# A change to a kernel

A Trainium2 kernel in raw Bass. Each change is traced through the code before it is run; then its result is given, and at the end why.

## The inputs

From the reference program:

~~~python
kernel_name = 'mk_prb_d2_jaxref_r8_3534d8'
~~~

The reference program's inputs, by name, type and shape:

~~~text
L0_attn_inputs: float32 [8, 1024, 128]
L0_attn_key_param_tokens: float32 [512, 128]
L0_attn_value_param_tokens: float32 [512, 128]
L0_ffn_norm_scale: float32 [128]
L0_ffn_wg: float32 [128, 16]
L0_ffn_bg: float32 [16]
L0_ffn_w1: float32 [16, 128, 256]
L0_ffn_b1: float32 [16, 256]
L0_ffn_w2: float32 [16, 128, 128]
L0_ffn_b2: float32 [16, 128]
L1_attn_Wq: float32 [128, 128]
L1_attn_Wk: float32 [128, 128]
L1_attn_Wv: float32 [128, 128]
L1_attn_Wb: float32 [128, 4]
L1_attn_conv_q_w: float32 [128, 1, 4]
L1_attn_conv_k_w: float32 [128, 1, 4]
L1_attn_conv_v_w: float32 [128, 1, 4]
L1_attn_rms_w: float32 [32]
L1_attn_Wo: float32 [128, 128]
L1_ffn_w_gate: float32 [352, 128]
L1_ffn_w_up: float32 [352, 128]
L1_ffn_w_down: float32 [128, 352]
~~~

## The kernel

This version passes the check below. Parts that the changes do not touch are left out, as marked.

~~~python
import math
from contextlib import ExitStack
import numpy as np
import concourse.bass as bass
from concourse import mybir
F32 = mybir.dt.float32
F32R = mybir.dt.float32r
BF16 = mybir.dt.bfloat16
I32 = mybir.dt.int32
ALU = mybir.AluOpType
ACT = mybir.ActivationFunctionType
AX = mybir.AxisListType.X
P = 128
BATCH, SEQ, DIM = 8, 1024, 128
TOKENS = BATCH * SEQ
TILE = 512
SUBS = TILE // P
TILES = TOKENS // TILE
NSUB = TOKENS // P
# ... lines 20 to 40 left out
        self.eng, self.sem, self.base, self.n = eng, sem, base, 0
# ... lines 42 to 45 left out
def wait_free(eng, sem, t, per_tile, depth=2):
# ... lines 47 to 51 left out
def wait_sent(eng, sems, t, u, per_tile):
    if isinstance(t, int) and t < 2:
        return
    eng.wait_ge(sems[u], (t // 2) * per_tile)
# ... lines 56 to 74 left out
def fp4(eng, chain, x, out, inv, scale, tmp, groups):
# ... lines 76 to 84 left out
    chain.step(eng.tensor_tensor(out, out, tmp, ALU.add))
# ... lines 86 to 95 left out
def fp4_round(eng, chain, x, over, neg_scale, groups):
    v = x.rearrange("p (g k) -> p g k", k=FP4)
    chain.step(eng.scalar_tensor_tensor(x, over, FP4_SHIFT * FP4_ONE, x, ALU.add, ALU.add))
    chain.step(eng.scalar_tensor_tensor(x, over, FP4_SHIFT * FP4_ONE, x, ALU.add, ALU.subtract))
    return eng.tensor_tensor(v, v, neg_scale.unsqueeze(2).to_broadcast([neg_scale.shape[0], groups, FP4]), ALU.mult)
def tile_of(ap, t, u):
    half = slice(GROUPS // 2 * u, GROUPS // 2 * u + GROUPS // 2)
    return ap[half, :, bass.ds(t // 2 * GROUP, GROUP)].rearrange("g p t -> p g t")
# ... lines 104 to 107 left out
def two_blocks_kernel(nc, x, key, value, norm_scale, wg, bg, w1, b1, w2, b2,
                      Wq, Wk, Wv, Wb, conv_q, conv_k, conv_v, rms_w, Wo, w_gate, w_up, w_down, out):
    with ExitStack() as ctx:
        def keep(name, shape, dt=F32):
            return ctx.enter_context(nc.sbuf_tensor(name, shape, dt))
        def scratch(name, shape, dt=F32):
            return nc.dram_tensor(name, shape, dt, kind="Internal").ap()
        w = dict(
            setup_sems=[],
            acc=keep("acc", [P, NSUB, DIM]),
            ident=keep("ident", [P, P]),
# ... lines 119 to 121 left out
            wo=keep("wos", [P, DIM]),
# ... lines 123 to 149 left out
        def first(name, shape, dt=F32):
            return early.enter_context(nc.sbuf_tensor(name, shape, dt))
# ... lines 152 to 163 left out
        with ExitStack() as front:
            def hold(name, shape, dt=F32):
                return front.enter_context(nc.sbuf_tensor(name, shape, dt))
# ... lines 167 to 170 left out
            with nc.sbuf_tensor("xsT", [P, TOKENS], F32) as xsT, \
                    nc.sbuf_tensor("logits", [P, NSUB, EXPERTS], F32) as logits, \
                    nc.sbuf_tensor("top", [P, NSUB, 8], F32) as top:
# ... lines 174 to 181 left out
def setup_pass(nc, w, x, key, value, norm_scale, wg, bg, w1, b1, w2, b2,
               Wq, Wk, Wv, Wb, conv_q, conv_k, conv_v, rms_w, Wo, w_gate, w_up, w_down):
    with ExitStack() as ctx:
        def sb(name, shape, dt=F32):
            return ctx.enter_context(nc.sbuf_tensor(name, shape, dt))
        def sem(name):
            w["setup_sems"].append(ctx.enter_context(nc.semaphore(name)))
            return w["setup_sems"][-1]
# ... lines 190 to 209 left out
        ps = [ctx.enter_context(nc.psum_tensor(f"setup_ps{i}", [P, 512], F32)) for i in range(7)]
# ... lines 211 to 220 left out
        acc = w["acc"]
# ... lines 222 to 224 left out
        def _(block):
            @block.sync
            def _(sp):
                for b in range(BATCH):
                    sp.dma_start(acc[:, 8 * b:8 * b + 8, :],
# ... lines 230 to 260 left out
            def _(pool):
# ... lines 262 to 264 left out
                fill.step(pool.memset(w["ident"][:, :], 0.0))
                fill.step(pool.memset(w["upper"][:, :, :], 1.0))
                fill.step(pool.affine_select(out=w["ident"][:, :], in_=w["ident"][:, :], compare_op=ALU.not_equal, fill=1.0,
# ... lines 268 to 285 left out
            def _(dve):
                for b in range(BATCH):
                    dve.wait_ge(x_loaded[b], 16)
                    for j in range(NSUB // BATCH * b, NSUB // BATCH * (b + 1)):
                        dve.bn_stats(st[:, j, :], acc[:, j, :]).then_inc(counted, 1)
# ... lines 291 to 293 left out
                chain.step(dve.tensor_scalar(diff[:, :], var[:, :], EPS, None, ALU.add))
# ... lines 295 to 299 left out
                dve.tensor_scalar(tmp[:, :], tmp[:, :], EPS, None, ALU.add).then_inc(to_root, 1)
# ... lines 301 to 305 left out
                chain.step(dve.tensor_scalar(w["wo"][:, :], wo_raw[:, :], rms_col[:, 0:1], float(HD) ** 0.5,
# ... lines 307 to 315 left out
                dve.tensor_copy(w["ident16"][:, :], w["ident"][:, :]).then_inc(chain_sem, 1)
# ... lines 317 to 324 left out
                for i in range(2):
                    dve.wait_ge(turned, 1 + i)
                    dve.tensor_copy(w["wgu"][:, i, :], ps[3 + i][:, 0:FFN]).then_inc(taken, 1)
                dve.wait_ge(turned, 3)
                for c, (at, n) in enumerate(FCH):
                    dve.tensor_copy(w["wd"][0:n, c, :], ps[5][0:n, P * c:P * c + P]).then_inc(taken, 1)
                dve.wait_ge(turned, 4)
                dve.tensor_copy(w["keyT"][:, :], ps[0][:, :]).then_inc(taken, 1)
                dve.wait_ge(turned, 5)
                dve.tensor_copy(w["gram_wg"][:, 0:DIM], ps[1][:, 0:DIM]).then_inc(taken, 1)
                dve.wait_ge(turned, 6)
                dve.tensor_copy(w["b1"][:, 0, :], ps[2][:, 0:EXPERTS]).then_inc(taken, 1)
                dve.tensor_scalar(w["b1"][:, 1, :], ps[2][:, EXPERTS:2 * EXPERTS], 1.0, None,
                                  ALU.add).then_inc(taken, 1)
                dve.wait_ge(taken, 9)
            @block.tensor
            def _(pe):
                pe.wait_ge(filled, 3 + 2 * HEADS)
                ident = w["ident"]
                pe.wait_ge(gu_ready, 1)
                for i in range(2):
                    for c, (at, n) in enumerate(FCH):
                        mm = pe.transpose(ps[3 + i][:, at:at + n], gu_q[0:n, 3 * i + c, :], ident[0:n, 0:n])
                    mm.then_inc(turned, 1)
                pe.wait_ge(down_ready, 1)
                for c, (at, n) in enumerate(FCH):
                    mm = pe.transpose(ps[5][0:n, P * c:P * c + P], down_q[:, at:at + n], ident[:, :])
                mm.then_inc(turned, 1)
                pe.wait_ge(loaded, sp_loads)
                for c in range(PC):
                    mm = pe.transpose(ps[0][:, P * c:P * c + P], key_rows[:, c, :], ident[:, :])
                mm.then_inc(turned, 1)
                for c in range(PC):
                    mm = pe.matmul(ps[1][:, 0:DIM], key_rows[:, c, :], key_rows[:, c, :], start=(c == 0),
# ... lines 359 to 361 left out
                for s in range(2):
                    mm = pe.transpose(ps[2][:, EXPERTS * s:EXPERTS * s + EXPERTS], b1_split[:, s, :],
                                      ident[0:EXPERTS, 0:EXPERTS])
# ... lines 365 to 370 left out
def variance(dve, chain, st, mean, var, diff, tmp):
    me, m2e, mo, m2o = (st[:, :, k] for k in (1, 2, 4, 5))
    chain.step(dve.tensor_tensor(mean[:, :], me, mo, ALU.add))
# ... lines 374 to 377 left out
    chain.step(dve.tensor_tensor(tmp[:, :], m2e, m2o, ALU.add))
    chain.step(dve.scalar_tensor_tensor(out=var[:, :], in0=tmp[:, :], scalar=1.0 / DIM, in1=diff[:, :],
                                        op0=ALU.mult, op1=ALU.add))
STATS_STEPS = 7
def second_stats(dve, chain, w, cols):
# ... lines 383 to 385 left out
    return dve.tensor_scalar(var, var, EPS, None, ALU.add)
# ... lines 387 to 394 left out
def turn_pass(nc, w, f):
    with ExitStack() as ctx:
        def sb(name, shape, dt=F32):
            return ctx.enter_context(nc.sbuf_tensor(name, shape, dt))
        def sem(name):
            return ctx.enter_context(nc.semaphore(name))
# ... lines 401 to 418 left out
        acc = w["acc"]
# ... lines 420 to 422 left out
        def _(block):
            @block.vector
            def _(dve):
                dve.tensor_scalar(one_rs[:, :], w["rs"][:, :], 1.0, None, ALU.add).then_inc(pre, 1)
# ... lines 427 to 429 left out
                def centre(t, u):
# ... lines 431 to 433 left out
                    for j in range(SUBS):
                        col = SUBS * t + j
                        dve.tensor_scalar(xm[u][:, j, :], acc[:, bass.ds(col, 1), :].rearrange("p a d -> p (a d)"),
                                          w["mean"][:, bass.ds(col, 1)], w["rr"][:, bass.ds(col, 1)],
                                          ALU.subtract, ALU.mult).then_inc(xm_ready, 1)
                def norms(t, u):
# ... lines 440 to 444 left out
                    for a in range(2):
# ... lines 446 to 448 left out
                        dve.tensor_tensor(lg[u][:, 2 * a:2 * a + 2, :], z[:, a, :, DIM:],
                                          w["bg"][:, :].unsqueeze(1).to_broadcast([P, 2, EXPERTS]),
                                          ALU.add).then_inc(z_read, 1)
                    dve.wait_ge(z_read, 4 * (t + 1))
                    dve.tensor_reduce(l2[u][:, :], zx[u][:, :, :], AX, ALU.add).then_inc(l2_ready, 1)
# ... lines 454 to 456 left out
                    dve.tensor_copy(f["logits"][:, bass.ds(SUBS * t, SUBS), :], lg[u][:, :, :]).then_inc(lg_done, 1)
                    chain.step(dve.tensor_copy(f["top"][:, bass.ds(SUBS * t, SUBS), :], top[u][:, :, :]))
# ... lines 459 to 469 left out
            def _(act):
                def keep_m(t, u):
                    act.wait_ge(m_turned, t + 1)
                    act.activation(f["xmT"][:, bass.ds(TILE * t, TILE)], tr[u][:, :], ACT.Copy).then_inc(m_kept, 1)
                def static_copy(t, u):
                    act.wait_ge(m_turned, t + 1)
                    wait_free(act, z_ready, t, 1)
                    act.activation(mT[u][:, :], tr[u][:, :], ACT.Copy).then_inc(m_static, 1)
                def residual(t, u):
                    act.wait_ge(xm_ready, (t + 1) * SUBS)
                    for j in range(SUBS):
                        col = SUBS * t + j
                        row = acc[:, bass.ds(col, 1), :].rearrange("p a d -> p (a d)")
                        act.activation(row, row, ACT.Identity, scale=one_rs[:, bass.ds(col, 1)],
                                       bias=nmean[:, bass.ds(col, 1)]).then_inc(acc_done, 1)
# ... lines 485 to 488 left out
                def keep_s(t, u):
                    act.wait_ge(s_turned, t + 1)
                    act.activation(f["xsT"][:, bass.ds(TILE * t, TILE)], trs[u][:, :], ACT.Copy).then_inc(s_kept, 1)
# ... lines 492 to 496 left out
            def _(pe):
                def turn_m(t, u):
# ... lines 499 to 501 left out
                    for j in range(SUBS):
                        mm = pe.transpose(tr[u][:, P * j:P * j + P], xm[u][:, j, :], w["ident"][:, :])
# ... lines 504 to 512 left out
                def turn_s(t, u):
                    pe.wait_ge(xs_ready, t + 1)
                    wait_free(pe, s_kept, t, 1)
                    for j in range(SUBS):
                        mm = pe.transpose(trs[u][:, P * j:P * j + P], xs[u][:, j, :], w["ident"][:, :])
                    mm.then_inc(s_turned, 1)
                sweep(pe, TILES, [(1, project_z), (0, turn_m), (2, turn_s)])
def tokens_pass(nc, w, f):
    with ExitStack() as ctx:
        def sb(name, shape, dt=F32):
            return ctx.enter_context(nc.sbuf_tensor(name, shape, dt))
        def sem(name):
            return ctx.enter_context(nc.semaphore(name))
# ... lines 526 to 538 left out
        acc, logits, top = w["acc"], f["logits"], f["top"]
        @nc_block(nc)
        def _(block):
            @block.vector
            def _(dve):
# ... lines 544 to 546 left out
                def find_fourth():
                    chain.step(dve.tensor_tensor(above[:, :, :], logits[:, :, :], fourth, ALU.is_gt))
                    chain.step(dve.tensor_tensor(ties[:, :, :], logits[:, :, :], fourth, ALU.is_equal))
                    chain.step(dve.tensor_reduce(room[:, :], above[:, :, :], AX, ALU.add))
                    chain.step(dve.tensor_scalar(room[:, :], room[:, :], -1.0, float(TOPK), ALU.mult, ALU.add))
                def count_ties():
                    a, b = ties, cum
                    for k in range(4):
                        d = 1 << k
                        dve.tensor_tensor(b[:, :, d:], a[:, :, d:], a[:, :, 0:EXPERTS - d], ALU.add)\
# ... lines 557 to 560 left out
                def choose():
# ... lines 562 to 564 left out
                    chain.step(dve.tensor_tensor(above[:, :, :], above[:, :, :], ties[:, :, :], ALU.add))
                    dve.tensor_tensor(cum[:, :, :], logits[:, :, :], spread(top[:, :, 0]), ALU.subtract)\
                       .then_inc(to_exp, 1)
                def share():
                    dve.wait_ge(exped, 1)
                    chain.step(dve.tensor_tensor(cum2[:, :, :], cum2[:, :, :], above[:, :, :], ALU.mult))
                    chain.step(dve.tensor_reduce(room[:, :], cum2[:, :, :], AX, ALU.add))
# ... lines 572 to 577 left out
                def gate_copy(t, u):
                    wait_free(dve, g_turned, t, 1)
                    dve.tensor_copy(gate_tile[u][:, :, :], cum2[:, bass.ds(SUBS * t, SUBS), :])\
# ... lines 581 to 585 left out
                def add(t, u):
                    dve.wait_ge(mixed, t + 1)
                    row = acc[:, bass.ds(SUBS * t, SUBS), :]
                    dve.tensor_tensor(row, row, ps_o[u][:, :, :], ALU.add).then_inc(added, 1)
                sweep(dve, TILES, [(0, gates), (4, gate_copy), (5, keep_g), (2, add)])
# ... lines 591 to 604 left out
            def _(pe):
                def score(t, u):
                    for c in range(PC):
                        if not (isinstance(t, int) and t == 0):
                            pe.wait_ge(gelued, (t - 1) * PC + c + 1)
                        pe.matmul(ps_w[c][:, :], w["keyT"][:, P * c:P * c + P],
                                  f["xsT"][:, bass.ds(TILE * t, TILE)], start=True, stop=True).then_inc(scored, 1)
                def turn_gates(t, u):
                    wait_free(pe, g_kept, t, 1)
                    pe.wait_ge(gate_copied, t + 1)
                    for j in range(SUBS):
                        mm = pe.transpose(ps_g[u][:, P * j:P * j + P], gate_tile[u][:, j, :], w["ident"][:, :])
# ... lines 617 to 627 left out
            def _(sp):
                def store_g(t, u):
                    sp.wait_ge(g_kept, t + 1)
                    sp.dma_start(f["gate"][:, bass.ds(TILE * t, TILE)], gateT[u][:, :]).then_inc(g_stored[u], 16)
# ... lines 632 to 634 left out
def experts_pass(nc, w, f):
    with ExitStack() as ctx:
        def sb(name, shape, dt=F32):
            return ctx.enter_context(nc.sbuf_tensor(name, shape, dt))
        def sem(name):
            return ctx.enter_context(nc.semaphore(name))
# ... lines 641 to 663 left out
        multiplied, weighted, down, added = sem("multiplied"), sem("weighted"), sem("down"), sem("moe_added")
# ... lines 665 to 668 left out
        acc = w["acc"]
# ... lines 670 to 695 left out
        def _(block):
            @block.sync
            def _(sp):
                def step(t, parity, e, more):
                    n, cols = t * E + e, bass.ds(TILE * t, TILE)
# ... lines 701 to 713 left out
            def _(pe):
# ... lines 715 to 731 left out
                def down_proj(t, parity, e):
                    bank = ps_y[parity].rearrange("p j d -> p (j d)")
                    if e % 2 == 0:
# ... lines 735 to 737 left out
                        pe.matmul(bank, w["w2"][:, e, :], glu_a[e % 4][:, :], start=(e == 0), stop=False,
                                  skip_group_check=True).then_inc(down, 1)
# ... lines 740 to 753 left out
                def turn_y(t, parity):
                    pe.wait_ge(y_copied, t + 1)
                    for j in range(SUBS):
                        mm = pe.transpose(ps_y[parity][:, j, :], yT[:, P * j:P * j + P], w["ident"][:, :])
# ... lines 758 to 774 left out
            def _(act):
                def split(e):
                    act.activation(w1_hi[:, e, :, :], w["w1"][:, e, :, :], ACT.Copy).then_inc(w1_hi_ready, 1)
                    if e % 2:
                        act.activation(w2_hi[:, e // 2, :], w["w2"][:, e, :], ACT.Copy).then_inc(w2_hi_ready, 1)
                def split_a(t, e):
# ... lines 781 to 784 left out
                    act.activation(a_hi[i % 2][:, :], glu_a[e % 4][:, :], ACT.Copy).then_inc(a_hi_ready, 1)
                def split_tile(t, parity):
                    if not (isinstance(t, int) and t < 2):
                        act.wait_ge(up_b, (t - 1) * E)
                    act.activation(x_hi[parity][:, :], f["xmT"][:, bass.ds(TILE * t, TILE)], ACT.Copy)\
                       .then_inc(x_hi_ready, 1)
                def step(t, parity, e, more):
# ... lines 792 to 800 left out
                    if before(t, e, 4):
                        if e % 2 == 0:
                            act.wait_ge(down, even_of(t, e) - 1)
# ... lines 804 to 814 left out
                    if isinstance(t, int) and t == 1 and e in SPLIT_AT:
                        whole, hi, _ = weights(SPLIT_AT[e])
                        act.activation(hi, whole, ACT.Copy).then_inc(weights_hi, 1)
                def copy_y(t, parity):
                    act.wait_ge(down, (t + 1) * HALF)
# ... lines 820 to 822 left out
                    act.activation(yT[:, :], ps_y[parity][:, :, :].rearrange("p j d -> p (j d)"), ACT.Copy)\
# ... lines 824 to 833 left out
            def _(dve):
# ... lines 835 to 852 left out
                def add(t, parity):
                    dve.wait_ge(y_turned, t + 1)
                    row = acc[:, bass.ds(SUBS * t, SUBS), :]
                    dve.tensor_tensor(row, row, ps_y[parity][:, :, :], ALU.add).then_inc(added, 1)
# ... lines 857 to 871 left out
                def split_tile(t, parity):
# ... lines 873 to 875 left out
                    dve.tensor_tensor(x_lo[parity][:, :], f["xmT"][:, bass.ds(TILE * t, TILE)], x_hi[parity][:, :],
                                      ALU.subtract).then_inc(x_lo_ready, 1)
                def count(t):
                    dve.wait_ge(added, t + 1)
                    for j in range(SUBS):
                        at = bass.ds(SUBS * t + j, 1)
                        dve.bn_stats(w["st"][:, at, :].rearrange("p a k -> p (a k)"),
                                     acc[:, at, :].rearrange("p a k -> p (a k)")).then_inc(counted, 1)
                def step(t, parity, e, more):
# ... lines 885 to 898 left out
                    if e == 8 and not (isinstance(t, int) and t == 0):
                        add(t - 1, 1 - parity)
# ... lines 901 to 907 left out
                def tail():
# ... lines 909 to 914 left out
                    add(TILES - 1, 1)
# ... lines 916 to 922 left out
def project_pass(nc, w, kept):
    with ExitStack() as ctx:
        def sb(name, shape, dt=F32):
            return ctx.enter_context(nc.sbuf_tensor(name, shape, dt))
        def sem(name):
            return ctx.enter_context(nc.semaphore(name))
# ... lines 929 to 960 left out
        out_ready, stored = sem("prj_out_ready"), [sem(f"prj_stored{i}") for i in range(2)]
        query_stored = [sem(f"query_stored{i}") for i in range(2)]
        no_past, past = sem("no_past"), sem("past")
        acc = w["acc"]
# ... lines 965 to 967 left out
        def _(block):
# ... lines 969 to 981 left out
            def _(dve):
# ... lines 983 to 1006 left out
                def quant_add(t, u):
                    dve.wait_ge(q_over_ready, t + 1)
                    x = xq[u][:, :, :].rearrange(flat)
                    dve.scalar_tensor_tensor(x, q_over[:, :], FP4_SHIFT * FP4_ONE, x, ALU.add, ALU.add)\
                       .then_inc(round_chain, 1)
                def quant_subtract(t, u):
                    dve.wait_ge(round_chain, 2 * t + 1)
                    x = xq[u][:, :, :].rearrange(flat)
                    dve.scalar_tensor_tensor(x, q_over[:, :], FP4_SHIFT * FP4_ONE, x, ALU.add, ALU.subtract)\
# ... lines 1016 to 1021 left out
                def heads_turn(t, u):
                    wait_sent(dve, stored, t, u, 64)
# ... lines 1024 to 1033 left out
                def sum_k(t, u):
                    dve.wait_ge(squared, 2 * t + 1)
                    wait_free(dve, inverted, t, 1, depth=1)
                    dve.tensor_reduce(n2[:, :], sums(0), AX, ALU.add).then_inc(head_chain, 1)
                def sum_q(t, u):
                    dve.wait_ge(squared, 2 * t + 2)
                    dve.tensor_reduce(w["q_norm2"][:, bass.ds(t, 1), :].rearrange("p a n -> p (a n)"), sums(1),
                                      AX, ALU.add).then_inc(head_chain, 1)
# ... lines 1042 to 1061 left out
            def _(act):
                for part in (nT_hi[0], nT_lo[0]):
                    act.activation(part[:, 0:HIST], w["ident"][:, 0:HIST], ACT.Copy, scale=0.0).then_inc(no_past, 1)
                def normalise(t, u):
# ... lines 1066 to 1069 left out
                    for j in range(SUBS):
                        at = bass.ds(SUBS * t + j, 1)
                        act.activation(xn[u][:, j, :], acc[:, at, :].rearrange("p a d -> p (a d)"), ACT.Identity,
# ... lines 1073 to 1086 left out
                def keep_n(t, u):
                    act.wait_ge(n_turned, t + 1)
                    wait_free(act, convolved, t, 4)
                    act.activation(nT_hi[u][:, HIST:], ps_n[:, :], ACT.Copy).then_inc(nT_ready, 1)
# ... lines 1091 to 1106 left out
                def keep_past(t, u):
                    if u == 0:
# ... lines 1109 to 1111 left out
                        for part in (nT_hi, nT_lo):
                            act.activation(part[1][:, 0:HIST], part[0][:, TILE:], ACT.Copy).then_inc(past, 1)
                def keep_q(t, u):
                    act.wait_ge(q_turned, t + 1)
                    wait_sent(act, q_stored, t, u, 16)
                    act.activation(qT[u][:, :], ps_q[:, :], ACT.Copy).then_inc(qT_ready, 1)
# ... lines 1118 to 1121 left out
            def _(pe):
                def turn(t, u):
# ... lines 1124 to 1126 left out
                    for j in range(SUBS):
                        mm = pe.transpose(ps_n[:, P * j:P * j + P], xn[u][:, j, :], w["ident"][:, :])
                    mm.then_inc(n_turned, 1)
                def turn_q(t, u):
# ... lines 1131 to 1133 left out
                    for j in range(SUBS):
                        mm = pe.transpose(ps_q[:, P * j:P * j + P], xq[u][:, j, :], w["ident"][:, :])
# ... lines 1136 to 1162 left out
            def _(sp):
                def store_q(t, u):
                    sp.wait_ge(qT_ready, t + 1)
                    sp.dma_start(kept["xq"][:, bass.ds(TILE * t, TILE)], qT[u][:, :]).then_inc(q_stored[u], 16)
                def store(t, u):
                    sp.wait_ge(out_ready, 2 * t + 2)
                    sp.dma_start(tile_of(kept["v"], t, u), by_group(v_out[u][:, :])).then_inc(stored[u], 16)
                    sp.dma_start(tile_of(kept["k"], t, u), by_group(k_out[u][:, :])).then_inc(stored[u], 16)
                    sp.dma_start(tile_of(kept["kr"], t, u), by_group(k_rows[u][:, :])).then_inc(stored[u], 16)
                    sp.dma_start(tile_of(kept["kq"][:, :, 0, :], t, u), by_group(kb_out[u][:, :]))\
                      .then_inc(stored[u], 16)
# ... lines 1174 to 1178 left out
                for u in range(2):
                    sp.wait_ge(q_stored[u], 16 * TILES // 2)
                    sp.wait_ge(stored[u], 64 * TILES // 2)
                    sp.wait_ge(query_stored[u], 16 * TILES // 2)
def delta_pass(nc, w, kept):
    with ExitStack() as ctx:
        def sb(name, shape, dt=F32):
            return ctx.enter_context(nc.sbuf_tensor(name, shape, dt))
        def sem(name):
            return ctx.enter_context(nc.semaphore(name))
        def ps(name, shape):
            return ctx.enter_context(nc.psum_tensor(name, shape, F32))
# ... lines 1191 to 1195 left out
        lt = sb("lt", [P, CH, NCH])
        BL = CH // 2
        STRIDE = BL * CH + BL
        lower_flat = [sb(f"lower{i}", [P, 2 * STRIDE]) for i in range(2)]
        tinv_flat = [sb(f"tinv{i}", [P, 2 * STRIDE]) for i in range(2)]
        prod = [sb(f"solve_prod{i}", [P, 2, BL, BL]) for i in range(2)]
        below = [sb(f"below{i}", [P, NCH, CH]) for i in range(2)]
        dn = sb("dn", [P, NCH, BL])
        half_way = sb("half_way", [P, NCH, CH])
        tt = [sb(f"tt{i}", [P, NCH, CH]) for i in range(2)]
        ak = [sb(f"ak{i}", [P, 2, NCH, CH]) for i in range(4)]
        o_buf = [sb(f"o_buf{i}", [P, NCH, CH]) for i in range(2)]
        S = [sb(f"S{h}", [P, HB, HD]) for h in range(2)]
        ST = [sb(f"ST{h}", [P, HB, HD]) for h in range(2)]
        rT = [sb(f"rT{h}", [P, HB, CH]) for h in range(2)]
        r = [sb(f"r{h}", [P, HB, CH]) for h in range(2)]
        mid = [sb(f"mid{h}", [P, HB, HD]) for h in range(2)]
        ps_g = [ps(f"dl_g{i}", [P, 8, 2, CH]) for i in range(2)]
# ... lines 1214 to 1220 stand in the diff
        t_ready, zeroed, passed = sem("t_ready"), sem("dl_zeroed"), sem("dl_passed")
        read_s, rt_ready, r_ready = sem("read_s"), sem("rt_ready"), sem("r_ready")
        mid_done, mid_ready, out_done = sem("mid_done"), sem("mid_ready"), sem("out_done")
        s_added, st_ready, o_copied, o_stored = sem("s_added"), sem("st_ready"), sem("o_copied"), [sem(f"o_stored{i}") for i in range(2)]
        dn_ready, dt_ready, blanked = sem("dn_ready"), sem("dt_ready"), sem("below_blanked")
        crossed, half_ready, joined = sem("crossed"), sem("half_ready"), sem("cross_joined")
        eye, eye_filled = sb("eye", [P, CH, CH]), sem("eye_filled")
        STEPS = 2 * CG
        QUARTERS = 4
        def whole_matrix(flat):
            return flat[:, 0:CH * CH].rearrange("p (i c) -> p i c", c=CH)
        def diagonal(flat):
            return flat[:, :].rearrange("p (b x) -> p b x", b=2)[:, :, 0:BL * CH]\
                             .rearrange("p b (r s) -> p b r s", s=CH)
        lower, tinv = [whole_matrix(a) for a in lower_flat], [whole_matrix(a) for a in tinv_flat]
        lower_blocks, tinv_blocks = [diagonal(a) for a in lower_flat], [diagonal(a) for a in tinv_flat]
        HALF = 8
        SOLVE = 2 * (BL - 1)
# ... lines 1239 to 1247 left out
        def _(block):
# ... lines 1249 to 1266 left out
                        sp.wait_ge(rt_ready, STEPS * (g - 1))
                    sp.dma_start(v_in[g % 2][:, :, :].rearrange(whole), kept["v"][g, :, :])\
                      .then_inc(v_loaded[g % 2], 16)
                load_k(0)
                load_k(1)
                load_v(0)
                load_k(2)
                for g in range(GROUPS):
                    if g + 1 < GROUPS:
                        load_v(g + 1)
                    if g + 3 < GROUPS:
                        load_k(g + 3)
                for u in range(2):
                    sp.wait_ge(o_stored[u], 16 * GROUPS // 2)
            @block.gpsimd
            def _(pool):
                fill = Chain(pool, eye_filled, 0)
                fill.step(pool.memset(eye[:, :, :], 0.0))
                fill.step(pool.affine_select(out=eye[:, :, :], in_=eye[:, :, :], compare_op=ALU.not_equal, fill=1.0,
# ... lines 1286 to 1292 stand in the diff
            @block.tensor
            def _(pe):
                def gram(g, quarters):
                    if quarters[0] == 0:
                        pe.wait_ge(k_loaded[g % 2], 48 * (g // 2 + 1))
                    for quarter in quarters:
                        n = QUARTERS * g + quarter
                        if n >= 2:
                            wait_before_product(pe, passed, gram_taken, n - 1)
                        for i in range(8):
                            for rows in heads():
                                mm = pe.matmul(ps_g[quarter % 2][rows, i, :, :], k_in[g % 2][rows, 8 * quarter + i, :],
                                               kq_in[g % 4][rows, :, 8 * quarter + i, :], start=True, stop=True)
                        mm.then_inc(grammed, 1)
                def cross(g):
                    pe.wait_ge(lt_copied, 2 * QUARTERS * (g + 1))
                    pe.wait_ge(dn_ready, g + 1)
                    if g == 0:
                        pe.wait_ge(blanked, 3)
                    else:
                        pe.wait_ge(t_ready, g)
                    for n in range(NCH):
                        for rows in heads():
                            mm = pe.matmul(ps_c[rows, n, :], below[g % 2][rows, n, :], dn[rows, n, :],
                                           start=True, stop=True)
                    mm.then_inc(crossed, 1)
                def join(g):
                    pe.wait_ge(dt_ready, g + 1)
                    wait_before_product(pe, passed, half_ready, g + 1)
                    for n in range(NCH):
                        for rows in heads():
# ... lines 1324 to 1335 stand in the diff
                            cross(g + 1)
                        if g + 1 < GROUPS and place == JOIN_PLACE:
                            join(g + 1)
                    for c in range(CG):
                        at = [g * STEPS + 2 * c + h for h in range(2)]
                        for h in range(2):
                            if g == 0 and c == 0:
                                pe.wait_ge(zeroed, 4)
                            else:
                                pe.wait_ge(st_ready, at[h] - 1)
                                wait_before_product(pe, passed, o_copied, at[h] - 1)
                            for b in range(HB):
                                n = (HB * h + b) * CG + c
                                for rows in heads():
                                    mm = pe.matmul(ps_s[h][rows, b, 0:64], ST[h][rows, b, :], kq_in[g % 4][rows, :, n, :],
                                                   start=(b == 0), stop=False, skip_group_check=True)
                            mm.then_inc(read_s, 1)
                        while_waiting(2 * c)
                        if c == 0:
                            pe.wait_ge(t_ready, g + 1)
                        for h in range(2):
                            wait_before_product(pe, passed, r_ready, at[h] + 1)
                            for b in range(HB):
                                n = (HB * h + b) * CG + c
                                for rows in heads():
# ... lines 1361 to 1367 stand in the diff
                                n = (HB * h + b) * CG + c
                                for rows in heads():
                                    mm = pe.matmul(ps_s[h][rows, b, 32:96], mid[h][rows, b, :], ak[g % 4][rows, :, n, :],
# ... lines 1371 to 1377 stand in the diff
                join(0)
                for g in range(GROUPS):
                    scan(g)
            @block.scalar
            def _(act):
                def set_eye(g):
                    if g >= 2:
                        act.wait_ge(t_ready, g - 1)
                    act.activation(tinv[g % 2], eye[:, :, :], ACT.Copy).then_inc(eyed, 1)
                def copy_gram(g, quarters):
                    if quarters[0] == 0 and g >= 1:
                        act.wait_ge(l_turned, g)
                        if g >= 2:
                            act.wait_ge(crossed, g - 1)
                    for quarter in quarters:
                        act.wait_ge(grammed, QUARTERS * g + quarter + 1)
                        act.activation(below[g % 2][:, 8 * quarter:8 * quarter + 8, BL:],
                                       ps_g[quarter % 2][:, :, 0, BL:], ACT.Copy,
                                       scale=w["upper"][:, 1, BL - 1:BL]).then_inc(lt_copied, 1)
                        act.activation(lt[:, :, 8 * quarter:8 * quarter + 8].rearrange("p c n -> p n c"),
                                       ps_g[quarter % 2][:, :, 0, :], ACT.Copy).then_inc(lt_copied, 1)
                def keep_half(g):
                    act.wait_ge(crossed, g + 1)
                    if g >= 1:
                        act.wait_ge(joined, g)
                    act.activation(half_way[:, :, 0:BL], ps_c[:, :, :], ACT.Copy).then_inc(half_ready, 1)
                def scan(g):
                    if g >= 2:
                        act.wait_ge(o_stored[g % 2], 16 * (g // 2))
                    if g + 2 < GROUPS:
                        set_eye(g + 2)
                    for c in range(CG):
                        at = [g * STEPS + 2 * c + h for h in range(2)]
                        if g + 2 < GROUPS and 2 * c in GRAM_PLACES:
                            copy_gram(g + 2, GRAM_PLACES[2 * c])
                        if g + 1 < GROUPS and 2 * c == CROSS_PLACE:
                            keep_half(g + 1)
                        for h in range(2):
# ... lines 1416 to 1418 left out
                            act.activation(mid[h][:, :, :], ps_m[h][:, :, :], ACT.Copy).then_inc(mid_ready, 1)
                        for h in range(2):
                            act.wait_ge(s_added, at[h] + 1)
                            chunks = o_buf[g % 2][:, :, :].rearrange("p (b c) t -> p b c t", c=CG)
                            act.activation(chunks[:, HB * h:HB * h + HB, c, :], ps_s[h][:, :, 32:64], ACT.Copy)\
# ... lines 1424 to 1438 left out
            def _(dve):
# ... lines 1440 to 1498 left out
                def update(g, c, h):
# ... lines 1500 to 1505 left out
                    dve.tensor_tensor(S[h][:, :, :], S[h][:, :, :], ps_s[h][:, :, 64:96], ALU.add)\
# ... lines 1507 to 1549 left out
def finish_pass(nc, w, kept, out):
    with ExitStack() as ctx:
        def sb(name, shape, dt=F32):
            return ctx.enter_context(nc.sbuf_tensor(name, shape, dt))
        def sem(name):
            return ctx.enter_context(nc.semaphore(name))
        def ps(name, shape):
            return ctx.enter_context(nc.psum_tensor(name, shape, F32))
# ... lines 1558 to 1563 left out
        oN = [sb(f"oN{i}", [P, TILE]) for i in range(2)]
# ... lines 1565 to 1571 left out
        result = [sb(f"result{i}", [P, SUBS, DIM]) for i in range(2)]
        ps_u = [[ps(f"fin_{a}{i}", [P, 512]) for i in range(2)] for a in "gu"]
        ps_h = [ps(f"fin_h{c}", [P, TILE]) for c in range(3)]
        ps_f = ps("fin_f", [P, SUBS, DIM])
# ... lines 1576 to 1582 left out
        down, final, stored = sem("ffn_down"), sem("final"), [sem(f"fin_stored{i}") for i in range(2)]
        round_chain = sem("h_round_chain")
        acc = w["acc"]
# ... lines 1586 to 1590 left out
        def _(block):
# ... lines 1592 to 1599 left out
            def _(sp):
                def load(t, u):
                    cols = bass.ds(TILE * t, TILE)
# ... lines 1603 to 1606 left out
                def store(t, u):
                    sp.wait_ge(final, t + 1)
                    sp.dma_start(out.rearrange("b s d -> (b s) d").rearrange("(j p) d -> p j d", p=P)
                                 [:, bass.ds(SUBS * t, SUBS), :], result[u][:, :, :]).then_inc(stored[u], 16)
                sweep(sp, TILES, [(0, load), (2, store)])
                for u in range(2):
                    sp.wait_ge(stored[u], 16 * TILES // 2)
            @block.tensor
            def _(pe):
                def up_proj(t, u, subtiles):
                    wait_landed(pe, x_loaded, t, u, 16)
                    for j in subtiles:
                        for a, read, done in ((0, silued, gate_up), (1, up_copied, up)):
                            if not (isinstance(t, int) and t == 0 and j < 2):
                                pe.wait_ge(read, SUBS * t + j - 1)
                            pe.matmul(ps_u[a][j % 2][:, 0:FFN], x_in[u][:, P * j:P * j + P], w["wgu"][:, a, :],
                                      start=True, stop=True).then_inc(done, 1)
                def turn_h(t, u):
                    pe.wait_ge(h_ready, 2 * (t + 1))
                    if not (isinstance(t, int) and t == 0):
                        pe.wait_ge(h_copied, 3 * t)
                    for c, (at, n) in enumerate(FCH):
                        for j in range(SUBS):
                            mm = pe.transpose(ps_h[c][0:n, P * j:P * j + P], hid[u][:, j, at:at + n],
                                              w["ident"][:, :])
                        mm.then_inc(h_turned, 1)
                def project(t, u):
                    pe.wait_ge(o_ready, t + 1)
                    pe.wait_ge(h_copied, 3 * (t + 1))
# ... lines 1636 to 1642 stand in the diff
                    mm.then_inc(down, 1)
                sweep(pe, TILES, [(2, turn_h), (0, lambda t, u: up_proj(t, u, (0, 1))), (2, project),
                                  (0, lambda t, u: up_proj(t, u, (2, 3)))])
            @block.scalar
            def _(act):
                def silu(t, u, subtiles):
                    wait_free(act, joined, t, 1)
                    for j in subtiles:
                        act.wait_ge(gate_up, SUBS * t + j + 1)
                        act.activation(gated[u][:, j, :], ps_u[0][j % 2][:, 0:FFN], ACT.Silu).then_inc(silued, 1)
                        act.wait_ge(up, SUBS * t + j + 1)
                        act.activation(lifted[u][:, j, :], ps_u[1][j % 2][:, 0:FFN], ACT.Copy).then_inc(up_copied, 1)
                def square_o(t, u):
                    act.wait_ge(turned, t + 1)
                    act.activation(sq[:, :], rows[:, :], ACT.Square).then_inc(squared, 1)
                def copy_h(t, u):
                    for c, (at, n) in enumerate(FCH):
                        act.wait_ge(h_turned, 3 * t + c + 1)
                        if c == 0 and not (isinstance(t, int) and t == 0):
                            act.wait_ge(down, t)
                        act.activation(hT[c][0:n, :], ps_h[c][0:n, :], ACT.Copy).then_inc(h_copied, 1)
                def size_h(t, u):
                    for h in range(2):
                        act.wait_ge(h_scaled, 2 * t + h + 1)
                        if not (isinstance(t, int) and t == 0):
                            act.wait_ge(h_ready, 2 * (t - 1) + h + 1)
                        act.activation(half(size, h), half(hid[u], h), ACT.Abs).then_inc(h_sized, 1)
# ... lines 1670 to 1678 stand in the diff
                    wait_landed(dve, o_loaded, t, u, 16)
                    if not (isinstance(t, int) and t == 0):
                        dve.wait_ge(o_ready, t)
                    dve.transpose(rows[:, :], o_in[u][:, :]).then_inc(turned, 1)
                def sum_o(t, u):
                    dve.wait_ge(turned, t + 1)
                    dve.wait_ge(squared, t + 1)
                    dve.tensor_reduce(m2[:, :], sq[:, :].rearrange("p (n d) -> p n d", d=HD), AX, ALU.add)\
                       .then_inc(o_chain, 1)
                def mean_o(t, u):
                    dve.wait_ge(o_chain, 3 * t + 1)
                    dve.scalar_tensor_tensor(m2[:, :], w["q_norm2"][:, bass.ds(t, 1), :].rearrange("p a n -> p (a n)"),
                                             EPS * HD * HD, m2[:, :], ALU.mult, ALU.add).then_inc(o_chain, 1)
                def divide_o(t, u):
                    dve.wait_ge(inverted, t + 1)
                    r = rows[:, :].rearrange("p (n d) -> p n d", d=HD)
                    dve.tensor_tensor(r, r, inv[:, :].unsqueeze(2).to_broadcast([P, NT, HD]), ALU.mult)\
                       .then_inc(o_chain, 1)
                def back_o(t, u):
                    dve.wait_ge(o_chain, 3 * t + 3)
                    wait_free(dve, down, t, 1)
                    dve.transpose(oN[u][:, :], rows[:, :]).then_inc(o_ready, 1)
# ... lines 1701 to 1731 left out
                def add_h(h):
                    def stage(t, u):
                        dve.wait_ge(h_over, 2 * t + h + 1)
                        x = half(hid[u], h)
                        dve.scalar_tensor_tensor(x, half(over, h), FP4_SHIFT * FP4_ONE, x, ALU.add, ALU.add)\
                           .then_inc(round_chain, 1)
                    return stage
                def subtract_h(h):
                    def stage(t, u):
                        dve.wait_ge(round_chain, 4 * t + 1 + h)
                        x = half(hid[u], h)
                        dve.scalar_tensor_tensor(x, half(over, h), FP4_SHIFT * FP4_ONE, x, ALU.add, ALU.subtract)\
                           .then_inc(round_chain, 1)
                    return stage
                def multiply_h(h):
                    def stage(t, u):
                        dve.wait_ge(round_chain, 4 * t + 3 + h)
                        dve.wait_ge(h_chain, 4 * t + 4)
# ... lines 1750 to 1763 stand in the diff
        "L1_attn_Wb", "L1_attn_conv_q_w", "L1_attn_conv_k_w", "L1_attn_conv_v_w", "L1_attn_rms_w", "L1_attn_Wo",
        "L1_ffn_w_gate", "L1_ffn_w_up", "L1_ffn_w_down"]
def kernel(**inputs):
    import concourse.bacc as bacc
    from concourse.bass_utils import run_bass_kernel_spmd
    nc = bacc.Bacc("TRN2", target_bir_lowering=False, num_devices=1)
    arrays, args = {}, []
    for name in _INS:
        a = np.ascontiguousarray(inputs[name])
        arrays[f"in_{name}"] = a
        args.append(nc.dram_tensor(f"in_{name}", a.shape, mybir.dt.from_np(a.dtype), kind="ExternalInput").ap())
    args.append(nc.dram_tensor("out_0", (BATCH, SEQ, DIM), F32, kind="ExternalOutput").ap())
    two_blocks_kernel(nc, *args)
    result = run_bass_kernel_spmd(nc, [arrays], core_ids=[0])
    return result.results[0]["out_0"]
~~~

## The check

Each version is built for the chip and then run in the instruction-level simulator with its race detector on. The run must end, and the outputs must be finite and agree with the reference within bounds. A version can fail by a data race, a semaphore race, a deadlock, NaN or inf, wrong values, a read of memory that it has not written, or a refusal by the build. The simulator fills memory that was never written with NaN and refuses most reads of bytes that still belong to an earlier tile.

## Change 1, to the kernel above

~~~diff
--- before.py
+++ after.py
@@ -1214,7 +1214,6 @@
         ps_s = [ps(f"dl_s{h}", [P, HB, 128]) for h in range(2)]
         ps_m = [ps(f"dl_m{h}", [P, HB, CH]) for h in range(2)]
         ps_c = ps("dl_c", [P, NCH, BL])
-        idle_in, ps_idle, idle_set = sb("idle_in", [P, 512], BF16), ps("dl_idle", [P, 512]), sem("idle_set")
         k_loaded, v_loaded = [sem(f"dl_k_loaded{i}") for i in range(2)], [sem(f"dl_v_loaded{i}") for i in range(2)]
         grammed, gram_taken, lt_copied = sem("grammed"), sem("gram_taken"), sem("lt_copied")
         l_turned, eyed, solve = sem("l_turned"), sem("eyed"), [sem(f"solve{i}") for i in range(2)]
@@ -1286,7 +1285,6 @@
                                              base=0, pattern=[[1, CH], [-1, CH]], channel_multiplier=0))
                 for part in (below[0], below[1], half_way):
                     pool.memset(part[:, :, :], 0.0).then_inc(blanked, 1)
-                pool.memset(idle_in[:, :], 0.0).then_inc(idle_set, 1)
                 for h in range(2):
                     pool.memset(S[h][:, :, :], 0.0).then_inc(zeroed, 1)
                     pool.memset(ST[h][:, :, :], 0.0).then_inc(zeroed, 1)
@@ -1324,12 +1322,8 @@
                             mm = pe.matmul(ps_c[rows, n, :], half_way[rows, n, :], tt[g % 2][rows, n, BL:],
                                            start=True, stop=True)
                     mm.then_inc(joined, 1)
-                def stay_awake(times):
-                    for _ in range(times):
-                        pe.matmul(ps_idle[:, :], idle_in[:, 0:P], idle_in[:, :], start=True, stop=True)
                 def scan(g):
                     def while_waiting(place):
-                        stay_awake(3 if place % 2 else 2)
                         if g + 2 < GROUPS and place in GRAM_PLACES:
                             gram(g + 2, GRAM_PLACES[place])
                         if g + 1 < GROUPS and place == CROSS_PLACE:
@@ -1361,7 +1355,6 @@
                                     mm = pe.matmul(ps_m[h][rows, b, :], tt[g % 2][rows, n, :], r[h][rows, b, :],
                                                    start=True, stop=True)
                             mm.then_inc(mid_done, 1)
-                        stay_awake(2)
                         for h in range(2):
                             wait_before_product(pe, passed, mid_ready, at[h] + 1)
                             for b in range(HB):
@@ -1371,7 +1364,6 @@
                                                    start=False, stop=(b == HB - 1), skip_group_check=True)
                             mm.then_inc(out_done, 1)
                         while_waiting(2 * c + 1)
-                pe.wait_ge(idle_set, 1)
                 gram(0, range(QUARTERS))
                 gram(1, range(QUARTERS))
                 cross(0)
@@ -1636,7 +1628,10 @@
                     if not (isinstance(t, int) and t == 0):
                         pe.wait_ge(final, t)
                     for j in range(SUBS):
-                        pe.matmul(ps_f[:, j, :], oN[u][:, P * j:P * j + P], w["wo"][:, :], start=True, stop=False)
+                        pe.matmul(ps_f[:, j, :], w["ident"][:, :],
+                                  acc[:, bass.ds(SUBS * t + j, 1), :].rearrange("p a d -> p (a d)"),
+                                  start=True, stop=False)
+                        pe.matmul(ps_f[:, j, :], oN[u][:, P * j:P * j + P], w["wo"][:, :], start=False, stop=False)
                         for c, (at, n) in enumerate(FCH):
                             mm = pe.matmul(ps_f[:, j, :], hT[c][0:n, P * j:P * j + P], w["wd"][0:n, c, :],
                                            start=False, stop=(c == 2))
@@ -1670,9 +1665,13 @@
                         act.wait_ge(h_sized, 2 * t + h + 1)
                         act.activation(half(over, h), half(size, h), ACT.Relu, scale=FP4_SHIFT,
                                        bias=minus_c[:, 0:1]).then_inc(h_over, 1)
+                def finish(t, u):
+                    act.wait_ge(down, t + 1)
+                    wait_sent(act, stored, t, u, 16)
+                    act.activation(result[u][:, :, :], ps_f[:, :, :], ACT.Copy).then_inc(final, 1)
                 act.wait_ge(c_set, 1)
                 sweep(act, TILES, [(1, square_o), (2, copy_h), (0, lambda t, u: silu(t, u, (0, 1))),
-                                   (1, size_h), (0, lambda t, u: silu(t, u, (2, 3)))])
+                                   (1, size_h), (2, finish), (0, lambda t, u: silu(t, u, (2, 3)))])
             @block.vector
             def _(dve):
                 def turn_o(t, u):
@@ -1750,14 +1749,9 @@
                         x = half(hid[u], h).rearrange(groups, k=FP4)
                         dve.tensor_tensor(x, x, spread(h_scale[:, :], h), ALU.mult).then_inc(h_ready, 1)
                     return stage
-                def finish(t, u):
-                    dve.wait_ge(down, t + 1)
-                    wait_sent(dve, stored, t, u, 16)
-                    dve.tensor_tensor(result[u][:, :, :], acc[:, bass.ds(SUBS * t, SUBS), :], ps_f[:, :, :],
-                                      ALU.add).then_inc(final, 1)
                 sweep(dve, TILES, [(1, turn_o), (1, join), (1, sum_o), (1, max_h), (1, mean_o), (1, scale_h),
                                    (1, invert_h), (1, divide_h(0)), (1, divide_h(1)), (1, negate_h),
-                                   (1, divide_o), (1, back_o), (1, add_h(0)), (2, finish), (1, add_h(1)),
+                                   (1, divide_o), (1, back_o), (1, add_h(0)), (1, add_h(1)),
                                    (1, subtract_h(0)), (1, subtract_h(1)), (1, multiply_h(0)), (1, multiply_h(1))])
 _INS = ["L0_attn_inputs", "L0_attn_key_param_tokens", "L0_attn_value_param_tokens", "L0_ffn_norm_scale", "L0_ffn_wg",
         "L0_ffn_bg", "L0_ffn_w1", "L0_ffn_b1", "L0_ffn_w2", "L0_ffn_b2", "L1_attn_Wq", "L1_attn_Wk", "L1_attn_Wv",
~~~

### Trace

1. The hunks, in order.
   - Delta pass, allocations: drops `idle_in` (SBUF), `ps_idle` (PSUM) and semaphore `idle_set`.
   - Pool: drops the memset of `idle_in`.
   - PE in delta: drops `stay_awake`, its call at the head of `while_waiting`, the call after `mid_done`, and `pe.wait_ge(idle_set, 1)`.
   - Finish pass, PE `project`: adds an identity matmul of `acc` with `start=True` ahead of the `oN` matmul, which becomes `start=False`.
   - Finish pass, ACT: gains `finish`, a Copy from `ps_f` to `result[u]` that increments `final`, at lag 2 between `size_h` and the second `silu`.
   - Finish pass, DVE: loses `finish` and its place in the sweep.

2. Does removing the idle names leave a dangling use or a lost order? The printed uses of `idle_in`, `ps_idle`, `idle_set` and `stay_awake` are all deleted. `idle_set` came after the eye fill and the three `blanked` memsets on Pool, so it could have covered those. The first PE consumer is `gram(0)`, which reads `k_in` and `kq_in` behind `pe.wait_ge(k_loaded[g % 2], 48 * (g // 2 + 1))`, that is 48 at g=0. `cross(0)` reads `below` behind `pe.wait_ge(blanked, 3)`. The first scan reads `ST` behind `pe.wait_ge(zeroed, 4)`, the count of two S and two ST memsets. Each Pool product keeps its own wait. The idle matmuls incremented nothing, so no count moves.

3. Does the idle removal disturb the products around it? After `mid_done`, the next output matmul still goes through `wait_before_product(pe, passed, mid_ready, at[h] + 1)`. The helper's body is left out, but its calls and their arguments are unchanged, and no idle matmul touched `passed`. Space only shrinks: 1 KiB of SBUF per partition and one PSUM bank.

4. Is the identity matmul legal? `w["ident"]` is F32 [128,128] in SBUF, and the moving slice `acc[:, SUBS*t+j, :]` flattens to F32 [128,128] with partitions in dim 0. Of the other operands of the group, `oN` and `wo` default to F32 as well. A register-offset moving operand appears on PE in `score` with `f["xsT"][:, bass.ds(TILE * t, TILE)]`. The product is ident transposed times acc, which is acc row for row: token row p of subtile j lands on partition p. That is the row layout `oN.T @ wo` gives, and the layout the removed add used.

5. Do the accumulation flags hold in the shared bank? `ps_f` is 4 x 128 x 4 = 2048 bytes, one bank. For j=0 the identity matmul starts, `oN` adds, three `hT` chunks add, and c == 2 stops. For j=1 the start clears the written-bits of the whole bank. The Trainium skill's page on PSUM says such a clear leaves data intact and harms only a group that still has matmuls to come. Group 0 is complete by then. The same holds through j=3, whose own last add sees its own bits set. The new `start=False` on `oN` follows the identity start to the same columns, so it adds. Sum: acc + o·wo + h·wd, as before apart from fp32 rounding order.

6. Who writes `acc` before PE reads it? The last writer printed is DVE `add` in the experts pass, with `add(TILES - 1, 1)` in `tail`. Project only reads it, through ACT. The finish pass is a later block; its removed DVE add read these bytes without any in-block wait on a writer, and the move to PE adds no writer in this block. `ident` is filled in setup and is already read on PE by `turn_h`. No write races with the read.

7. `finish` on ACT, by hand. At t=0 it waits `down` >= 1; `wait_sent` returns for t<2; it copies and `final` becomes 1. SP `store(0)` waits `final` >= 1. PE `project(1)` waits `final` >= 1 before overwriting `ps_f`, so the bank is never shared. At t=2, `stored[0]` must reach 16, which is store 0 complete; at t=15, `stored[1]` must reach 7 x 16 = 112, stores 1 to 13. Each slot has its own semaphore, so a later DMA cannot fill an earlier count. Input and output shapes are both [128,4,128], and ACT may read PSUM.

8. Can the new place in ACT deadlock? At step s, ACT runs square_o(s-1), copy_h(s-2), silu(s;0,1), size_h(s-1), finish(s-2), silu(s;2,3). PE runs turn_h(s-2), up(s;0,1), project(s-2), up(s;2,3).
   - `finish(s-2)` needs `project(s-2)`, which needs `h_copied` 3(s-1) from the earlier `copy_h`, `o_ready` s-1 from DVE's step s-1, and `final` s-2 from ACT's step s-1.
   - PE's `up(s;0,1)` needs `silued` up to 4s, all from ACT's step s-1. `up(s;2,3)` needs 4s+1 and 4s+2, from ACT's first silu at step s.
   - `size_h(s-1)` needs DVE's `h_scaled` at step s, on a path that printed waits do not tie to finish(s-2).
   - Last, s=17: finish(15) needs project(15), then SP drains with 16 x 8 = 128 per slot.
   Every edge points backwards, so no cycle forms.

9. Does DVE lose a cover it relied on? Its old finish(s-3) at step s-1 implied project(s-3), hence turn_h(s-3) had read `hid`, before join(s-1) rewrote the same slot. Join's lines are left out, but it consumes `gated` and `lifted` of tile s-1. A wait for those reaches ACT's silu(s-1;2,3), fed by up(s-1;2,3), which PE issues after project(s-3). The skill's page on TensorE says matmuls complete in program order, so that chain also orders the `hid` read. `back_o` keeps `wait_free(dve, down, t, 1)`, giving down >= t-1 before `oN[u]` is rewritten; at t=2, down >= 1 means project(0) is done. `round_chain` had no increment from finish, so 4t+1 through 4t+4 keep their meaning.

10. The DVE sweep's greatest lag falls from 2 to 1. The body of `sweep` is left out; printed lists have greatest lags of 2 and 5, and engines meet only through counts, so the shorter list changes only when DVE ends.

11. The riskiest new access is ACT's read of `ps_f` against PE's next identity start; it is closed by `act.wait_ge(down, t + 1)` on one side and `pe.wait_ge(final, t)` on the other. The remaining doubt lies in hidden `sweep` and `join` lines. The forecast is a pass.

Verdict before the run: it passes the check (chance of passing: 88 in 100).

### Result

The version failed with a data race.

~~~text
RaceCondition: Single-core race (core 0)
WRITE(below0) without proper synchronization with prior op WRITE(below0) which is Pool instruction #56, but this WRITE is only synchronized with Pool instructions through #55.
Prior Instruction I-7112 :  PL Memset wait:S[eye_filled]>=2 out=[dt.float32@below0_set:[[1024, 128], [1, 1024]]] mode=Const constant=0  update:S[below_blanked]++1
Current Instruction I-13839 : ACT Activation wait:S[grammed]>=1 out=[dt.float32@below0_set+16:[[1024, 128], [32, 8], [1, 16]]] in=[dt.float32@dl_g0_set+16:[[512, 128], [64, 8], [1, 16]], 0, dt.float32@upper_set+47:[[64, 128], [1, 1]], 0] func=ActivationFunctionType.Copy  update:S[lt_copied]++1
~~~

## Trying a fix

The prior write is Pool instruction #56, the memset of `below[0]` that makes the first `blanked` increment. The later write is ACT's `copy_gram(0)` Copy into columns BL onward, waiting only for `grammed` >= 1. ACT is ordered with Pool through #55. Before the change, Pool set `idle_set` after all three `blanked` memsets, and PE took `pe.wait_ge(idle_set, 1)` before `gram(0)`, so `grammed` carried that order to ACT. Deleting that wait broke the chain; step 2 of the trace checked PE's readers only. A late memset could erase copied values. ACT must wait for `blanked` >= 3 before its first `below` write. This also covers `below[1]`; `half_way` is already covered through `crossed`. Waiting at ACT guards the writer and leaves PE's gram free.

~~~diff
--- before.py
+++ after.py
@@ -1378,4 +1378,6 @@
                     act.activation(tinv[g % 2], eye[:, :, :], ACT.Copy).then_inc(eyed, 1)
                 def copy_gram(g, quarters):
+                    if g == 0:
+                        act.wait_ge(blanked, 3)
                     if quarters[0] == 0 and g >= 1:
                         act.wait_ge(l_turned, g)
~~~

All three memsets complete before ACT's first copy into `below`, and ACT's program order covers the later copies. Pool makes exactly three `blanked` increments, and the printed fills wait for nothing from ACT, so no cycle is expected. No space or other count changes. The remaining risk is a second fault in the finish pass, hidden by this early race, notably in the left-out lines of `join` or `sweep`. Chance of passing: 87 in 100.

The patched version passed the check.

The pass confirms that the wait gives ACT's first copies into `below` a path from Pool's memsets, and that no second fault hid in the finish pass in simulation; the patched version was not run on a chip. It cures the fault and keeps every hunk of the change. The count of 3 also waits for the `half_way` memset, which these copies do not need. That the one wait at g == 0 also covers the copies into `below[1]` rests on ACT calling `copy_gram(0)` before `copy_gram(1)`, in lines that are left out.

## Why change 1 failed

The deciding rule comes from the Trainium skill's architecture page: engines run in parallel and synchronize only through semaphores, so two engines' writes to the same bytes need a semaphore path. Before the change that path ran through PE's wait on `idle_set`. `pe.wait_ge(blanked, 3)` in `cross` comes behind its wait on `lt_copied`, too late to replace it. On a chip too, a late memset could zero copied Gram values; whether the timing would meet it is not run.

The trace in hindsight. Step 2 went wrong. It asked whether `idle_set` "could have covered those" memsets, then followed only PE's reads: `k_in`, `below` behind `blanked`, `ST` behind `zeroed`. Its conclusion, "Each Pool product keeps its own wait", left out ACT, although `copy_gram` is printed. Listing every toucher of `below[0]`, and walking from Pool's memset to each, would have shown the path running through the deleted PE wait.

The last sentence of step 2 compounds this: it looked at what the idle matmuls incremented, and not at the order the idle wait passed on. What step 3 states of the later products and of the space holds, but it too leaves that order out. `half_way`, by contrast, stays covered, because ACT's `keep_half` waits for `crossed`, which PE raises after `blanked` reaches 3. Steps 4 to 8 on the finish pass are consistent with the patched version, which keeps those hunks. Step 11 put the remaining doubt in the hidden `sweep` and `join` lines, which was wrong too: the fault lay in the delta pass, in the order that step 2 had closed.

To carry over. When a removed wait names a semaphore raised after other work on its engine, list every buffer written by that earlier work and every engine that touches it. For each one, find a remaining path, including paths that ran through the waiting engine's own increments.
